# Rescheduling of the attention period's stream elements and of the post-attention steps (output projection, norm, router) across ACT, DVE, Pool and PE

A Trainium2 kernel in raw Bass, reviewed for correctness before it was run.

## The reference

~~~python
import numpy as np
import jax
import jax.numpy as jnp
def _softmax(x, axis=-1):
    return jax.nn.softmax(x, axis=axis)
def _gelu(x):
    return jax.nn.gelu(x, approximate=True)
def _silu(x):
    return jax.nn.silu(x)
def _sigmoid(x):
    return jax.nn.sigmoid(x)
def _layernorm(x, axis=-1, eps=1e-05):
    m = jnp.mean(x, axis=axis, keepdims=True)
    v = jnp.var(x, axis=axis, keepdims=True)
    return (x - m) / jnp.sqrt(v + eps)
def _scatter_add(tgt, idx, src, axis=0):
    return tgt.at[idx].add(src)
def _segment_sum(src, seg, n):
    return jax.ops.segment_sum(src, seg, n)
kernel_name = 'mk_seq_preln_d1_jaxref_r8_5d24b1'
def setup_inputs(seed: int=0):
    np.random.seed(seed)
    _w = jnp.asarray
    def _L0_attn_setup():
        import jax, jax.numpy as jnp
        import numpy as np
        import math
        B, N, D = (2, 512, 128)
        NUM_LAYERS = 12
        INIT_RANGE = 0.02
        key = jax.random.key(seed)
        k1, k2 = jax.random.split(key)
        hidden_states = jax.random.normal(k1, (B, N, D), dtype=jnp.float32)
        std = INIT_RANGE / math.sqrt(2.0 * NUM_LAYERS * D)
        queries = jax.random.normal(k2, (D, D), dtype=jnp.float32) * std
        return {'hidden_states': hidden_states, 'queries': queries}
    _L0_attn_in = _L0_attn_setup()
    def _L0_ffn_setup():
        import jax, jax.numpy as jnp
        import numpy as np
        HID = 128
        NH = 16
        NKV = 4
        HD = HID // NH
        E = 8
        TOPK = 2
        FFN = 256
        EPS = 1e-05
        THETA = 10000.0
        def _rmsnorm(x, w):
            var = jnp.mean(x * x, axis=-1, keepdims=True)
            return x * jax.lax.rsqrt(var + EPS) * w
        def _rope_tables(S):
            inv_freq = 1.0 / THETA ** (jnp.arange(0, HD, 2, dtype=jnp.float32) / HD)
            freqs = jnp.arange(S, dtype=jnp.float32)[:, None] * inv_freq[None, :]
            emb = jnp.concatenate([freqs, freqs], axis=-1)
            return (jnp.cos(emb), jnp.sin(emb))
        def _apply_rope(t, cos, sin):
            t1, t2 = jnp.split(t, 2, axis=-1)
            rot = jnp.concatenate([-t2, t1], axis=-1)
            return t * cos[None, :, None, :] + rot * sin[None, :, None, :]
        key = jax.random.key(seed)
        ks = jax.random.split(key, 6)
        B, S = (1, 256)
        x = jax.random.normal(ks[0], (B, S, HID), dtype=jnp.float32)
        wqkv = jax.random.normal(ks[1], ((NH + 2 * NKV) * HD, HID), dtype=jnp.float32) * 0.02
        wo = jax.random.normal(ks[2], (HID, NH * HD), dtype=jnp.float32) * 0.02
        gate_w = jax.random.normal(ks[3], (E, HID), dtype=jnp.float32) * 0.02
        w13 = jax.random.normal(ks[4], (E, 2 * FFN, HID), dtype=jnp.float32) * 0.02
        w2 = jax.random.normal(ks[5], (E, HID, FFN), dtype=jnp.float32) * 0.02
        return {'x': x, 'ln1_w': jnp.ones((HID,), jnp.float32), 'ln2_w': jnp.ones((HID,), jnp.float32), 'wqkv': wqkv, 'wo': wo, 'gate_w': gate_w, 'w13': w13, 'w2': w2}
    _L0_ffn_in = _L0_ffn_setup()
    _d = {'L0_attn_hidden_states': _L0_attn_in['hidden_states'], 'L0_attn_queries': _L0_attn_in['queries'], 'L0_ffn_ln1_w': _L0_ffn_in['ln1_w'], 'L0_ffn_ln2_w': _L0_ffn_in['ln2_w'], 'L0_ffn_wqkv': _L0_ffn_in['wqkv'], 'L0_ffn_wo': _L0_ffn_in['wo'], 'L0_ffn_gate_w': _L0_ffn_in['gate_w'], 'L0_ffn_w13': _L0_ffn_in['w13'], 'L0_ffn_w2': _L0_ffn_in['w2']}
    _x0 = _d['L0_attn_hidden_states']
    _d['L0_attn_hidden_states'] = jax.random.normal(jax.random.fold_in(jax.random.key(seed), 1), (2, 1024, 128), dtype=_x0.dtype)
    del _x0
    return _d
def reference(L0_attn_hidden_states, L0_attn_queries, L0_ffn_ln1_w, L0_ffn_ln2_w, L0_ffn_wqkv, L0_ffn_wo, L0_ffn_gate_w, L0_ffn_w13, L0_ffn_w2):
    def _L0_attn_ref(hidden_states, queries):
        import jax, jax.numpy as jnp
        import numpy as np
        import math
        B, N, D = (2, 512, 128)
        NUM_LAYERS = 12
        INIT_RANGE = 0.02
        q = jnp.einsum('bnd,ed->bne', hidden_states, queries)
        pre_attn = jnp.einsum('bne,bme->bnm', q, hidden_states)
        attention = jnp.einsum('bnm,bmd->bnd', pre_attn, hidden_states)
        return attention
    def _L0_ffn_ref(x, ln1_w, ln2_w, wqkv, wo, gate_w, w13, w2):
        import jax, jax.numpy as jnp
        import numpy as np
        HID = 128
        NH = 16
        NKV = 4
        HD = HID // NH
        E = 8
        TOPK = 2
        FFN = 256
        EPS = 1e-05
        THETA = 10000.0
        def _rmsnorm(x, w):
            var = jnp.mean(x * x, axis=-1, keepdims=True)
            return x * jax.lax.rsqrt(var + EPS) * w
        def _rope_tables(S):
            inv_freq = 1.0 / THETA ** (jnp.arange(0, HD, 2, dtype=jnp.float32) / HD)
            freqs = jnp.arange(S, dtype=jnp.float32)[:, None] * inv_freq[None, :]
            emb = jnp.concatenate([freqs, freqs], axis=-1)
            return (jnp.cos(emb), jnp.sin(emb))
        def _apply_rope(t, cos, sin):
            t1, t2 = jnp.split(t, 2, axis=-1)
            rot = jnp.concatenate([-t2, t1], axis=-1)
            return t * cos[None, :, None, :] + rot * sin[None, :, None, :]
        B, S, _ = x.shape
        h = _rmsnorm(x, ln1_w)
        qkv = jnp.einsum('bsh,oh->bso', h, wqkv)
        q = qkv[..., :NH * HD].reshape(B, S, NH, HD)
        k = qkv[..., NH * HD:(NH + NKV) * HD].reshape(B, S, NKV, HD)
        v = qkv[..., (NH + NKV) * HD:].reshape(B, S, NKV, HD)
        cos, sin = _rope_tables(S)
        q = _apply_rope(q, cos, sin)
        k = _apply_rope(k, cos, sin)
        groups = NH // NKV
        k = jnp.repeat(k, groups, axis=2)
        v = jnp.repeat(v, groups, axis=2)
        scale = HD ** (-0.5)
        scores = jnp.einsum('bqhd,bkhd->bhqk', q, k) * scale
        causal = jnp.tril(jnp.ones((S, S), dtype=bool))
        scores = jnp.where(causal[None, None], scores, jnp.finfo(scores.dtype).min)
        probs = jax.nn.softmax(scores, axis=-1)
        attn = jnp.einsum('bhqk,bkhd->bqhd', probs, v).reshape(B, S, NH * HD)
        x = x + jnp.einsum('bso,ho->bsh', attn, wo)
        h = _rmsnorm(x, ln2_w).reshape(-1, HID)
        T = h.shape[0]
        logits = jnp.einsum('th,eh->te', h, gate_w)
        rprobs = jax.nn.softmax(logits.astype(jnp.float32), axis=-1)
        topw, topi = jax.lax.top_k(rprobs, TOPK)
        topw = topw / jnp.sum(topw, axis=-1, keepdims=True)
        wfull = jnp.zeros((T, E), jnp.float32).at[jnp.arange(T)[:, None], topi].set(topw)
        wfull = wfull.astype(h.dtype)
        out = jnp.zeros((T, HID), h.dtype)
        for e in range(E):
            w1 = w13[e, :FFN]
            w3 = w13[e, FFN:]
            g = jax.nn.silu(h @ w1.T) * (h @ w3.T)
            out = out + jnp.einsum('tf,hf->th', g, w2[e]) * wfull[:, e:e + 1]
        return x + out.reshape(B, S, HID)
    x = L0_attn_hidden_states
    x = x + _L0_attn_ref(_layernorm(x, axis=-1), L0_attn_queries)
    x = x + _L0_ffn_ref(_layernorm(x, axis=-1), L0_ffn_ln1_w, L0_ffn_ln2_w, L0_ffn_wqkv, L0_ffn_wo, L0_ffn_gate_w, L0_ffn_w13, L0_ffn_w2)
    return x
_drawn_inputs = setup_inputs
def setup_inputs(seed=0):
    import zlib
    import numpy as np
    out = dict(_drawn_inputs(seed))
    spreads = {'L0_ffn_ln1_w': (1.0, 0.6), 'L0_ffn_ln2_w': (1.0, 0.6)}
    factors = {'L0_ffn_wqkv': 8.0,
     'L0_ffn_wo': 8.0,
     'L0_ffn_gate_w': 8.0,
     'L0_ffn_w13': 8.0,
     'L0_ffn_w2': 8.0}
    for name, (base, spread) in spreads.items():
        noise = np.random.default_rng([zlib.crc32(name.encode()), seed]).standard_normal(out[name].shape)
        drawn = base * np.exp(spread * noise) if base else spread * noise
        out[name] = jnp.asarray(drawn.astype(out[name].dtype))
    for name, factor in factors.items():
        out[name] = (out[name] * factor).astype(out[name].dtype)
    return out
~~~

## The kernel before

This version passed the check below.

Parts that the change does not touch are left out, as marked.

~~~python
import concourse.bass as bass
from concourse import mybir
from contextlib import ExitStack
P = 128
B, S, HID = 2, 1024, 128
NH, NKV, HD = 16, 4, 8
REP = NH // NKV
E, FFN = 8, 256
EPS = 1e-5
T = S // P
C2 = 512
NC_ = S // C2
TC = C2 // P
NG = B * NKV
QK0, RQ0, K0, RK0, V0 = 0, 128, 256, 288, 320
WQK = 352
MASKED = -3.0e38
S_UNITS = []
for _i in range(T):
    for _k0, _nb in ((0, min(_i + 1, TC)), (TC, _i + 1 - TC)):
        if _nb > 0:
            _per = TC // _nb if _nb < 3 else 1
            for _h in range(0, REP, _per):
                S_UNITS.append((_i, _k0, _nb, list(range(_h, _h + _per))))
N_LOW = sum(1 for u in S_UNITS if u[0] < TC)
STREAM = [("s", u) for u in S_UNITS]
for _pos, _what in ((2, ("t", 1)), (14, ("o", 1)), (N_LOW + 6, ("t", 0)), (32, ("o", 0))):
    STREAM.insert(_pos, _what)
NSB = 3
NE = len(STREAM)
assert NE % NSB == 0
T1, T0, O1, O0 = (STREAM.index(x) for x in (("t", 1), ("t", 0), ("o", 1), ("o", 0)))
UNIT_OF = [sum(1 for x in STREAM[:e] if x[0] == "s") for e in range(NE)]
def issued(n, e):
    if STREAM[e][0] == "s":
        return n < NG
    if e == T0:
        return n < NG
    return n >= {T1: 1, O0: 1, O1: 2}[e] and (n < NG + (2 if e == O1 else 1))
_ORDER = [(n, e) for n in range(NG + 2) for e in range(NE) if issued(n, e)]
TAIL = _ORDER.index((NG, T1))
def idx(n, e):
    return _ORDER.index((n, e)) if isinstance(n, int) else n * NE - 4 + e
def bank_no(n, e):
    if isinstance(n, int):
        return NSB - 1 if n >= NG else idx(n, e) % NSB
    return (e - 4) % NSB
assert all(idx(n, e) == n * NE - 4 + e for n in (2, 5, NG - 1) for e in range(NE))
SLOTS = [(c, j) for c in range(NC_) for j in range(TC * (c + 1))]
NS = len(SLOTS)
NU = 2 * NS
NPB = 6
LAG = 2
def slot_cols(c, j):
    q0 = max(0, (j - TC * c) * P)
    return q0, C2 - q0
DIAG = [j >= TC * c for c, j in SLOTS]
MASK_NO = [2 * sum(DIAG[:s]) for s in range(NS)]
NMASK = 2 * sum(DIAG)
def period_items():
    main = []
    for s, (c, j) in enumerate(SLOTS):
        w = slot_cols(c, j)[1] / C2
        main += [(0.45 * w, ("st", s, 0)), (0.45 * w, ("st", s, 1)),
                 (0.92 * slot_cols(*SLOTS[(s - LAG) % NS])[1] / C2, ("pv", s))]
    cols = [x[1][2] * len(x[1][3]) * P / C2 if x[0] == "s" else 0.3 if x[0] == "t" else 1.2 for x in STREAM]
    on_pe = [0.22 * c + (0.15 if x[0] == "s" else 0) for c, x in zip(cols, STREAM)]
    on_dve = [0.54 * c + 0.13 for c in cols]
    total, read = sum(m[0] for m in main), sum(on_dve)
    items, e, pe_t, dve_t, done, main_done = [], 0, 0.0, 0.0, [], 0.0
    for k, (cost, item) in enumerate(main):
        while e < NE and (e < NSB or done[e - NSB] + 0.1 <= pe_t) \
                and sum(on_dve[:e]) / read <= (main_done + 0.5 * cost) / total + 0.02:
            items.append(("e", e))
            pe_t += on_pe[e]
            dve_t = max(dve_t, pe_t + 0.1) + on_dve[e]
            done.append(dve_t)
            e += 1
        items.append(item)
        pe_t += cost
        main_done += cost
    return items + [("e", k) for k in range(e, NE)]
ITEMS = period_items()
LAGD = 3
def build_program(nc, x_in, queries, ln1, ln2, wqk, wo_t, gate_t, w13_t, w2_t,
                  cos_q, sin_q, cos_k, sin_k, out):
    F, FR, BF = mybir.dt.float32, mybir.dt.float32r, mybir.dt.bfloat16
    ALU, ACT, AX = mybir.AluOpType, mybir.ActivationFunctionType, mybir.AxisListType
    ctx = ExitStack()
    with ctx:
        def sb(name, shape, dt=F, scope=ctx):
            return scope.enter_context(nc.sbuf_tensor(name, shape, dt))
        def sem(name):
            return ctx.enter_context(nc.semaphore(name))
        q_scr = nc.dram_tensor("q_scr", [NG * REP, 2, HD, S], F, kind="Internal").ap()
        k_scr = nc.dram_tensor("k_scr", [4, NG * HD, S], F, kind="Internal").ap()
        g_scr = nc.dram_tensor("g_scr", [E, B * S], F, kind="Internal").ap()
        x = sb("x", [P, B * T, HID])
        y = sb("y", [P, B * T, HID])
        otok = sb("otok", [P, T, NG, 32])
        w13h, w13l = sb("w13h", [P, E, 2 * FFN], FR), sb("w13l", [P, E, 2 * FFN], FR)
        w2h, w2l = sb("w2h", [P, E, 2, HID], FR), sb("w2l", [P, E, 2, HID], FR)
        qmat = sb("qmat", [P, HID])
        ln1c, ln2c = sb("ln1c", [P, 1]), sb("ln2c", [P, 1])
        wqk_sb = sb("wqk_sb", [P, WQK])
        wo_sb = sb("wo_sb", [P, HID])
        gate_sb = sb("gate_sb", [P, E])
        ident = sb("ident", [P, P])
        ident_bf, mask_bf = sb("ident_bf", [P, P], BF), sb("mask_bf", [P, P], BF)
        tick = sb("tick", [P, 2])
        tri = sb("tri", [P, E, E])
        v_all = sb("v_all", [P, NG, T, 32])
        warm = sb("warm", [P, 1])
        m_half = sb("m_half", [P, T])
        stats = sb("stats", [P, B * T, 6])
        mv = sb("mv", [P, B * T, 2])
        var_t = sb("var_t", [P, B, 2, T])
        rstd = sb("rstd", [P, B, 2, T])
        rms = sb("rms", [P, B * T])
        gate_w = sb("gate_w", [P, B * T, E])
        mx = sb("mx", [P, NC_, TC, REP])
        mx2 = sb("mx2", [P, TC, REP])
        neg = sb("neg", [P, NC_, REP, 2, TC])
        m_rows = [sb(f"m_rows{c}", [32, P]) for c in range(NC_)]
        o_sb = [sb(f"o_sb{c}", [P, C2]) for c in range(NC_)]
        o_rec = [sb(f"o_rec{c}", [P, TC, REP]) for c in range(NC_)]
        s_ab = ExitStack()
        w13r, w2r = sb("w13r", [P, E, 2 * FFN], F, s_ab), sb("w2r", [P, E, 2, HID], F, s_ab)
        sk_stk = [sb(f"sk_stk{i}", [P, REP, S], FR, s_ab) for i in range(2)]
        s_a = ExitStack()
        h_a, ht_a, g_sb, m_sb, q_hi, q_lo, k_hi, k_lo = [], [], [], [], [], [], [], []
        for b in range(B):
            h_a.append(sb(f"h_a{b}", [P, T, HID], F, s_a))
            ht_a.append(sb(f"ht_a{b}", [P, S], F, s_a))
            g_sb.append(sb(f"g_sb{b}", [P, HID], F, s_a))
            m_sb.append(sb(f"m_sb{b}", [P, HID], F, s_a))
            q_hi.append(sb(f"q_hi{b}", [P, S], FR, s_a))
            q_lo.append(sb(f"q_lo{b}", [P, S], FR, s_a))
            k_hi.append(sb(f"k_hi{b}", [64, C2], FR, s_a))
            k_lo.append(sb(f"k_lo{b}", [64, C2], FR, s_a))
            if b == 0:
                cq, sq = sb("cq", [P, S], F, s_a), sb("sq", [P, S], F, s_a)
                ck, sk = sb("ck", [64, C2], F, s_a), sb("sk", [64, C2], F, s_a)
                t_cos = [sb(f"t_cos{i}", [P, C2], F, s_a) for i in range(2)]
                t_sin = sb("t_sin", [P, C2], F, s_a)
        s_a.close()
        s_b = ExitStack()
        sq_stk = [sb(f"sq_stk{i}", [P, S], FR, s_b) for i in range(2)]
        tq_stk, tk_stk, v_stk = [], [], []
        for i in range(2):
            tq_stk.append([sb(f"tq_stk{i}{t}", [P, S], FR, s_b) for t in range(2)])
            tk_stk.append(sb(f"tk_stk{i}", [P, S], FR, s_b))
# ... lines 153 to 161 left out
        stats2, mv2 = sb("stats2", [P, T, 6], F, s_c), sb("mv2", [P, T, 2], F, s_c)
        lg, ex = sb("lg", [P, T, E], F, s_c), sb("ex", [P, T, E], F, s_c)
        cmp1, cmp2 = sb("cmp1", [P, T, E, E], F, s_c), sb("cmp2", [P, T, E, E], F, s_c)
        r8 = sb("r8", [P, 2, T], F, s_c)
        gate_wt = [sb(f"gate_wt{b}", [E, S], F, s_c) for b in range(B)]
        wbc = [sb(f"wbc{i}", [P, C2], F, s_c) for i in range(4)]
        silu = [sb(f"silu{i}", [P, C2], F, s_c) for i in range(2)]
        sw = [sb(f"sw{i}", [P, C2], F, s_c) for i in range(2)]
        gg = [sb(f"gg{i}", [P, C2], F, s_c) for i in range(2)]
        gh = [sb(f"gh{i}", [P, C2], FR, s_c) for i in range(4)]
        gl = [sb(f"gl{i}", [P, C2], FR, s_c) for i in range(4)]
        out_t = sb("out_t", [P, C2], F, s_c)
        s_c.close()
        bank = [ctx.enter_context(nc.psum_tensor(f"bank{i}", [P, C2], F)) for i in range(2)]
        pair = [ctx.enter_context(nc.psum_tensor(f"pair{i}", [P, 2, C2], F)) for i in range(2)]
        obank = [ctx.enter_context(nc.psum_tensor(f"obank{i}", [P, C2], F)) for i in range(2)]
        BK = [bank[0][:, :], bank[1][:, :], pair[0][:, 0, :], pair[0][:, 1, :],
              pair[1][:, 0, :], pair[1][:, 1, :], obank[0][:, :], obank[1][:, :]]
        ld_x = [sem(f"ld_x{b}") for b in range(B)]
        ld_w = sem("ld_w")
        ld_rope = sem("ld_rope")
        ld_moe = sem("ld_moe")
        cst = sem("cst")
        zeroed = sem("zeroed")
        vq = sem("vq")
        a_var = sem("a_var")
        a_std = sem("a_std")
        a_h = sem("a_h")
        a_tr = sem("a_tr")
        a_ht = sem("a_ht")
        a_g, a_gs = sem("a_g"), sem("a_gs")
        a_m, a_ms = sem("a_m"), sem("a_ms")
        a_att, a_x1 = sem("a_att"), sem("a_x1")
        a_qk = [sem(f"a_qk{b}") for b in range(B)]
        a_v, a_vs = sem("a_v"), sem("a_vs")
        a_mul = sem("a_mul")
        a_sum = sem("a_sum")
        a_hi = sem("a_hi")
        a_lo = sem("a_lo")
        scr_q = [sem(f"scr_q{b}") for b in range(B)]
        scr_k = [sem(f"scr_k{b}") for b in range(B)]
        w_hi, w_lo = sem("w_hi"), sem("w_lo")
        ld_s = [sem(f"ld_s{i}") for i in range(2)]
        ld_t = [sem(f"ld_t{i}") for i in range(2)]
        s_ready, s_free = sem("s_ready"), sem("s_free")
        m_neg = sem("m_neg")
        n_hi, n_mx = sem("n_hi"), sem("n_mx")
        n_rc = sem("n_rc")
        ld_m = [[sem(f"ld_m{c}{i}") for i in range(2)] for c in range(NC_)]
        t_done = sem("t_done")
        e_done = sem("e_done")
        k_done = sem("k_done")
        pv_done = sem("pv_done")
        o_cp = sem("o_cp")
        c_tr, c_cp = sem("c_tr"), sem("c_cp")
        c_wo, c_h = sem("c_wo"), sem("c_h")
        c_var, c_rms = sem("c_var"), sem("c_rms")
        c_lg = sem("c_lg")
        c_sh, c_ex = sem("c_sh"), sem("c_ex")
        c_hi, c_lo, c_w = sem("c_hi"), sem("c_lo"), sem("c_w")
        c_gt, c_gc = sem("c_gt"), sem("c_gc")
        cv = sem("cv")
        gw_st = sem("gw_st")
        ld_b = [sem(f"ld_b{i}") for i in range(4)]
        d_a, d_u = sem("d_a"), sem("d_u")
        d_s, d_sw, d_g = sem("d_s"), sem("d_sw"), sem("d_g")
        d_hi, d_lo = sem("d_hi"), sem("d_lo")
        d_dn = sem("d_dn")
        d_o, d_tr = sem("d_o"), sem("d_tr")
        d_x = sem("d_x")
        d_acc = sem("d_acc")
        st = sem("st")
        block = ctx.enter_context(nc.Block())
        out_v = out.rearrange("b (t p) d -> (b t) p d", p=P)
        x_v = x_in.rearrange("b (t p) d -> b p t d", p=P)
        K_DONE = Q_DONE = 16 * 2 * NC_
        S_BANKS = [BK[0], BK[1], BK[7]]
        o_acc = obank[0]
        XA = [(BK[0], BK[1], BK[6], BK[7]), (BK[2], BK[3], BK[4], BK[5])]
        BANKS_C = [(BK[0], BK[1]), (BK[3], BK[5])]
        C_AT = {"act": ((3, 11, 15), (4, 15, 19)),
                "dve": ((2, 2, 3, 3, 3, 4, 4, 6, 6, 7, 8, 8, 8, 8, 8, 8, 10, 10),
                        (6, 7, 8, 9, 10, 12, 13, 16, 17, 18, 20, 21, 22, 23, 24, 25, 28, 29)),
                "root": (3, 10), "pe": ((1, 2, 5, 6, 9), (3, 5, 14, 17, 27))}
        def stage_c(engine, steps, b, at):
            for i, f in enumerate(steps):
                if C_AT[engine][b][i] == at:
                    f(b, BANKS_C[b])
        @block.sync
        def _(sp):
            sp.dma_start(x[:, 0:T, :], x_v[0]).then_inc(ld_x[0], 16)
            for dst, src in ((qmat[:, :], queries), (ln1c[:, :], ln1), (ln2c[:, :], ln2),
                             (wqk_sb[:, :], wqk), (wo_sb[:, :], wo_t), (gate_sb[:, :], gate_t)):
                sp.dma_start(dst, src).then_inc(ld_w, 16)
            sp.dma_start(x[:, T:2 * T, :], x_v[1]).then_inc(ld_x[1], 16)
            for dst, src in ((cq, cos_q), (sq, sin_q), (ck, cos_k), (sk, sin_k)):
                sp.dma_start(dst[:, :], src).then_inc(ld_rope, 16)
            sp.dma_start(w13r[:, :, :], w13_t.rearrange("e h f -> h e f")).then_inc(ld_moe, 16)
            sp.dma_start(w2r[:, :, :, :],
                         w2_t.rearrange("e (t p) h -> p e t h", p=P)).then_inc(ld_moe, 16)
            def write_k(b):
                sp.wait_ge(a_hi, 3 * b + 1)
                sp.wait_ge(a_lo, 3 * b + 1)
                rows_ = NKV * HD
                kv = k_scr.rearrange("(s r) m n -> m s r n", r=2)[rows_ * b:rows_ * (b + 1)]
                for s, part in enumerate((k_hi[b], k_lo[b])):
                    for c in range(NC_):
                        sp.dma_start(kv[:, s, :, C2 * c:C2 * (c + 1)],
                                     part[32 * c:32 * (c + 1), :].bitcast(F).unsqueeze(1)
                                     .broadcast_to([32, 2, C2])).then_inc(scr_k[b], 16)
            def write_q(b, c):
                sp.wait_ge(a_hi, 3 * b + 2 + c)
                sp.wait_ge(a_lo, 3 * b + 2 + c)
                for s, part in enumerate((q_hi[b], q_lo[b])):
                    sp.dma_start(q_scr[NKV * REP * b:NKV * REP * (b + 1), s, :, C2 * c:C2 * (c + 1)],
                                 part[:, C2 * c:C2 * (c + 1)].bitcast(F)).then_inc(scr_q[b], 16)
            def q_rows(n, r):
                return q_scr[bass.ds(REP * n + r, 1), :, :, :].rearrange("h s d n -> h (s d n)") \
                    .broadcast_to([2, 2 * HD * S])
            def k_rows(n):
                return k_scr[:, bass.ds(HD * n, HD), :]
            def load_sk(n, par):
                for r in range(REP):
                    sp.dma_start(sk_stk[par][32 * r:32 * (r + 1), r, :].bitcast(F), k_rows(n)).then_inc(ld_s[par], 16)
            def load_sq(n, par):
                for r in range(REP):
                    sp.dma_start(sq_stk[par][32 * r:32 * (r + 1), :].bitcast(F), q_rows(n, r)).then_inc(ld_s[par], 16)
            def load_t(n, par):
                for t in range(2):
                    for j in range(2):
                        r = 2 * t + j
                        sp.dma_start(tq_stk[par][t][64 * j:64 * j + 32, :].bitcast(F),
                                     q_rows(n, r)).then_inc(ld_t[par], 16)
                for j in range(2):
                    sp.dma_start(tk_stk[par][64 * j:64 * j + 32, :].bitcast(F),
                                 k_rows(n)).then_inc(ld_t[par], 16)
                sp.dma_start(v_stk[par][:, :, :].rearrange("p t n -> p (t n)"),
                             v_all[:, bass.ds(n, 1), :, :].rearrange("p g t n -> p (g t n)")).then_inc(ld_t[par], 16)
            def load_m(n, c, par):
                sp.wait_ge(s_free, idx(n, T0) + 1 if c == 0 else idx(n + 1, T1) + 1)
                for r in range(REP):
                    j = r % 2
                    sp.dma_start(
                        tq_stk[par][r // 2][64 * j + 32:64 * j + 34, C2 * c:C2 * (c + 1)].bitcast(F)
                        .rearrange("p (i n) -> p i n", i=TC),
                        m_rows[c][8 * r:8 * (r + 1), :]).then_inc(ld_m[c][par], 16)
            def next_t(n, par):
                if isinstance(n, int) and n == 0:
                    for sem_, count in ((scr_k[1], K_DONE), (scr_q[1], Q_DONE), (a_vs, B)):
                        sp.wait_ge(sem_, count)
                else:
                    sp.wait_ge(pv_done, NS * n)
                load_t(n + 1, 1 - par)
            def period(n, par, s_next=True, t_next=True, m_next=True):
                load_m(n, 1, par)
                if isinstance(n, int) and n == 0:
                    next_t(n, par)
                if s_next:
                    sp.wait_ge(s_ready, idx(n, NE - 1) + 1)
                    load_sk(n + 2, par)
                    load_sq(n + 2, par)
                if t_next and not (isinstance(n, int) and n == 0):
                    next_t(n, par)
                if m_next:
# ... lines 326 to 376 left out
        def _(pool):
# ... lines 378 to 426 left out
            def period(n, last=False):
                for s, (c, j) in enumerate(SLOTS):
                    if not DIAG[s]:
                        continue
                    for t in range(2):
# ... lines 432 to 437 left out
                        pool.affine_select(out=blk, in_=blk, compare_op=ALU.is_ge, fill=0.0, base=0,
                                           pattern=[[0, 2], [1, P]], channel_multiplier=-1).then_inc(k_done, 1)
                        if last and v == 2 * C_AT["root"][0] + 1:
                            c_root(0)
            def c_root(b):
                pool.wait_ge(c_var, b + 1)
                r = rms[:, T * b:T * (b + 1)]
                pool.tensor_tensor(r, r, m_half[:, :], ALU.pow).then_inc(c_rms, 1)
            period(0)
            with pool.Fori(1, NG - 1) as n:
                period(n)
            period(NG - 1, last=True)
            def chunk(ch, first=False):
                for m in range(2 * E):
                    pool.wait_ge(d_hi, 2 * E * ch + m + 1)
                    if not (first and m < 4):
                        pool.wait_ge(d_dn, 2 * E * ch + m - 3)
                    pool.tensor_tensor(gl[m % 4][:, :], gg[m % 2][:, :], gh[m % 4][:, :].bitcast(F),
                                       ALU.subtract).then_inc(d_lo, 1)
                    if first and m == C_AT["root"][1]:
                        c_root(1)
            chunk(0, first=True)
            with pool.Fori(1, B * NC_) as ch:
                chunk(ch)
        @block.scalar
        def _(act):
            def copy_t(b, n, banks, scale=None):
                for c in range(NC_):
                    act.wait_ge(a_tr, 2 * n + c + 1)
                    dst = ht_a[b][:, C2 * c:C2 * (c + 1)]
                    if scale is None:
                        act.copy(dst, banks[c]).then_inc(a_ht, 1)
                    else:
                        act.activation(dst, banks[c], ACT.Copy, scale=scale).then_inc(a_ht, 1)
            act.wait_ge(cst, 1)
            act.activation(warm[:, :], warm[:, :], ACT.Sqrt)
            def root(b, n):
                act.wait_ge(a_var, n)
                act.activation(var_t[:, b, :, :], var_t[:, b, :, :], ACT.Sqrt).then_inc(a_std, 1)
            root(0, 1)
            for b in range(B):
                X = XA[b]
                if b == 1:
                    root(0, 3)
                act.wait_ge(a_g, b + 1)
                act.copy(g_sb[b][:, :], X[0][:, 0:HID]).then_inc(a_gs, 1)
                if b == 0:
                    root(1, 2)
                copy_t(b, b, X[1:3])
                act.wait_ge(a_m, b + 1)
                act.copy(m_sb[b][:, :], X[3][:, 0:HID]).then_inc(a_ms, 1)
            copy_t(0, B, XA[0][2:4], ln1c[:, 0:1])
            root(1, 4)
            copy_t(1, B + 1, XA[1][2:4], ln1c[:, 0:1])
            for b in range(B):
                act.wait_ge(a_sum, 3 * b + 1)
                act.copy(k_hi[b][:, :], t_cos[(3 * b) % 2][0:64, :]).then_inc(a_hi, 1)
                act.wait_ge(a_sum, 3 * b + 2)
                act.copy(q_hi[b][:, 0:C2], t_cos[(3 * b + 1) % 2][:, :]).then_inc(a_hi, 1)
                act.wait_ge(a_sum, 3 * b + 3)
                act.copy(q_hi[b][:, C2:S], t_cos[(3 * b + 2) % 2][:, :]).then_inc(a_hi, 1)
                act.wait_ge(a_v, b + 1)
                act.wait_ge(cst, 13)
                act.copy(v_all[:, NKV * b:NKV * (b + 1), :, 0:HD].rearrange("p g t d -> p t g d"),
                         XA[b][0][:, 0:T * NKV * HD].rearrange("p (t g d) -> p t g d", t=T, g=NKV)
                         ).then_inc(a_vs, 1)
            act.wait_ge(ld_moe, 32)
            act.copy(w2h[:, :, :, :], w2r[:, :, :, :]).then_inc(w_hi, 1)
            for i in range(2):
                e0, e1 = i * E // 2, (i + 1) * E // 2
                act.copy(w13h[:, e0:e1, :], w13r[:, e0:e1, :]).then_inc(w_hi, 1)
            for sem_, count in ((scr_k[1], K_DONE), (scr_q[1], Q_DONE)):
                act.wait_ge(sem_, count)
            def o_copy(n, c):
                act.wait_ge(pv_done, NS * n + (TC if c == 0 else NS))
                if not (isinstance(n, int) and n == 0):
                    act.wait_ge(s_ready, idx(n, O0) + 1 if c == 0 else idx(n + 1, O1) + 1)
                act.copy(o_sb[c][:, :], o_acc[:, :]).then_inc(o_cp, 1)
            def c_ot(b, X):
                for c in range(NC_):
                    act.wait_ge(c_tr, 4 * b + c + 1)
                    act.copy(ot[b][:, C2 * c:C2 * (c + 1)], X[c]).then_inc(c_cp, 1)
            def c_h2t(b, X):
                for c in range(NC_):
                    cs = slice(S * b + C2 * c, S * b + C2 * (c + 1))
                    act.wait_ge(c_tr, 4 * b + 2 + c + 1)
                    act.activation(h2t[:, cs], X[c], ACT.Copy, scale=ln2c[:, 0:1]).then_inc(c_cp, 1)
                    act.activation(h2h[:, cs], X[c], ACT.Copy, scale=ln2c[:, 0:1]).then_inc(c_hi, 1)
            def c_exp(b, X):
                act.wait_ge(c_sh, b + 1)
                act.activation(ex[:, :, :], lg[:, :, :], ACT.Exp).then_inc(c_ex, 1)
            C_STEPS = [c_ot, c_h2t, c_exp]
            def period(n, first=False, last=False):
                for v in range(NU):
                    c, j = SLOTS[v // 2]
                    w = slot_cols(c, j)[1]
                    act.wait_ge(t_done, NU * n + v + 1)
                    if not (first and v < NPB):
                        act.wait_ge(pv_done, NS * n + (v - NPB) // 2 + 1)
                    act.activation(pt[:, v % NPB, :, 0:w], pair[v % 2][:, :, 0:w], ACT.Exp).then_inc(e_done, 1)
                    if v == 2 * LAG - 1 and not first:
                        o_copy(n - 1, 1)
                    if v == 2 * (TC + LAG) - 1:
                        o_copy(n, 0)
                    if last:
                        stage_c("act", C_STEPS, 0, v)
            period(0, first=True)
            with act.Fori(1, NG - 1) as n:
                period(n)
            period(NG - 1, last=True)
            o_copy(NG - 1, 1)
            def finish():
                act.copy(out_t[:, :], obank[0][:, :]).then_inc(d_o, 1)
            def hi_part(ch, m, first):
                act.wait_ge(d_g, 2 * E * ch + m + 1)
                if not (first and m < 4):
                    act.wait_ge(d_dn, 2 * E * ch + m - 3)
                act.copy(gh[m % 4][:, :], gg[m % 2][:, :]).then_inc(d_hi, 1)
            def chunk(ch, first=False):
                for m in range(2 * E):
                    if m == LAGD and not first:
                        act.wait_ge(d_dn, 2 * E * ch)
                        finish()
                    act.wait_ge(d_a, 2 * E * ch + m + 1)
                    if not (first and m < 2):
                        act.wait_ge(d_sw, 2 * E * ch + m - 1)
                    act.activation(silu[m % 2][:, :], bank[m % 2][:, :], ACT.Silu).then_inc(d_s, 1)
                    if m:
                        hi_part(ch, m - 1, first)
                    if isinstance(ch, int):
                        stage_c("act", C_STEPS, 1, 2 * E * ch + m)
                hi_part(ch, 2 * E - 1, False)
            chunk(0, first=True)
            chunk(1)
            with act.Fori(2, B * NC_) as ch:
                chunk(ch)
            act.wait_ge(d_dn, 2 * E * B * NC_)
            finish()
        @block.vector
        def _(dve):
            steps = [0]
            def link(ins):
                steps[0] += 1
                ins.then_inc(vq, 1)
                dve.wait_ge(vq, steps[0])
            def variance(b):
                for i in range(T * b, T * (b + 1)):
                    last = dve.bn_stats(stats[:, i, :], x[:, i, :])
                link(last)
                for i in range(T * b, T * (b + 1)):
                    last = dve.bn_aggr(mv[:, i, :], stats[:, i, :])
                link(last)
                dve.tensor_scalar(var_t[:, b, 0, :], mv[:, bt[b], 1], EPS, None, ALU.add)
                dve.tensor_scalar(var_t[:, b, 1, :], mv[:, bt[b], 1], 1.0 + EPS, EPS * EPS,
                                  ALU.mult, ALU.add).then_inc(a_var, 1)
            def inverse(b, n):
                dve.wait_ge(a_std, n)
                link(dve.reciprocal(rstd[:, b, :, :], var_t[:, b, :, :]))
            def normalise(b, dst, which, ready=None):
                for i in range(T):
                    k = T * b + i
                    last = dve.tensor_scalar(dst(i), x[:, k, :], mv[:, k, 0:1],
                                             rstd[:, b, which, i:i + 1], ALU.subtract, ALU.mult)
                    if ready is not None and i % TC == TC - 1:
                        last.then_inc(ready, 1)
            bt = [slice(T * b, T * (b + 1)) for b in range(B)]
            for b in range(B):
                dve.wait_ge(ld_x[b], 16)
                variance(b)
                inverse(b, b + 1)
                normalise(b, lambda i: h_a[b][:, i, :], 0, a_h)
            for b in range(B):
# ... lines 610 to 619 left out
            for n in range(3 * B):
                b, i = n // 3, n % 3
                X = XA[b]
# ... lines 623 to 643 left out
            def element(n, half, par, e, no, bk):
# ... lines 645 to 647 left out
                if kind == "s":
# ... lines 649 to 654 left out
                    if UNIT_OF[e] == N_LOW - 1:
                        dve.wait_ge(s_free, no + 1)
                        negate(n, 0)
                    if e == NE - 1:
                        dve.wait_ge(s_free, no + 1)
                        dve.tensor_tensor(mx[:, 1, :, :], mx[:, 1, :, :], mx2[:, :, :], ALU.max).then_inc(n_mx, 1)
# ... lines 661 to 685 left out
            def c_x2(c):
                def step(b, X):
                    dve.wait_ge(c_wo, 2 * b + c + 1)
                    ys = y[:, T * b + TC * c:T * b + TC * (c + 1), :].rearrange("p t d -> p (t d)")
                    c_link(dve.tensor_tensor(ys, ys, X[c], ALU.add))
                return step
            def c_stats(c):
                def step(b, X):
                    for i in range(TC * c, TC * (c + 1)):
                        last = dve.bn_stats(stats2[:, i, :], y[:, T * b + i, :])
                    c_link(last)
                return step
            def c_ms(b, X):
                for i in range(T):
# ... lines 700 to 704 left out
            def c_norm(c):
                def step(b, X):
                    dve.wait_ge(c_rms, b + 1)
                    for i in range(TC * c, TC * (c + 1)):
                        k = T * b + i
                        last = dve.tensor_scalar(h2[:, k, :], y[:, k, :], rms[:, k:k + 1], None, ALU.mult)
                    last.then_inc(c_h, 1)
                return step
            def c_lo_part(c):
                def step(b, X):
                    bs = slice(S * b + C2 * c, S * b + C2 * (c + 1))
                    dve.wait_ge(c_hi, 2 * b + c + 1)
                    dve.tensor_tensor(h2l[:, bs], h2t[:, bs], h2h[:, bs].bitcast(F),
                                      ALU.subtract).then_inc(c_lo, 1)
                return step
            def c_shift(b, X):
                dve.wait_ge(c_lg, b + 1)
# ... lines 722 to 745 left out
            def c_gate_rows(c):
                def step(b, X):
                    dve.wait_ge(c_gt, 2 * b + c + 1)
                    dve.tensor_copy(gate_wt[b][:, C2 * c:C2 * (c + 1)], X[c][0:E, :]).then_inc(c_gc, 1)
                return step
            C_STEPS = [c_x2(0), c_x2(1), c_stats(0), c_stats(1), c_ms, c_norm(0), c_norm(1),
                       c_lo_part(0), c_lo_part(1), c_shift, c_greater, c_equal, c_before, c_either,
                       c_rank, c_top2, c_gate_rows(0), c_gate_rows(1)]
            def period(n, half, par, last=False, first=False):
                for k, item in enumerate(ITEMS):
# ... lines 756 to 759 left out
                    if item[0] == "e":
                        e = item[1]
                        if not isinstance(n, int) or issued(n + 1, e):
                            element(n + 1, half + par, 1 - par, e, idx(n + 1, e), bank_no(n + 1, e))
                    elif last and item[0] == "st" and item[2] == 1:
                        stage_c("dve", C_STEPS, 0, item[1])
            for e in range(NE):
                if issued(0, e):
                    element(0, 0, 0, e, idx(0, e), bank_no(0, e))
# ... lines 769 to 780 left out
            def chunk(ch, first=False):
                for m in range(2 * E):
# ... lines 783 to 798 left out
                    if isinstance(ch, int):
                        stage_c("dve", C_STEPS, 1, 2 * E * ch + m)
            chunk(0, first=True)
            chunk(1)
# ... lines 803 to 806 left out
        def _(pe):
# ... lines 808 to 815 left out
            for b in range(B):
                X = XA[b]
# ... lines 818 to 837 left out
            def project_k(b):
                X = XA[b]
# ... lines 840 to 870 left out
            def element(n, half, par, e, no, bk):
                kind, u = STREAM[e]
                bk = S_BANKS[bk]
                if isinstance(n, int) and n >= NG:
                    pe.wait_ge(s_free, no)
                elif not (isinstance(no, int) and no < NSB):
                    pe.wait_ge(s_free, no - NSB + 1)
                if kind == "s":
                    i, k0, nb, heads = u
# ... lines 880 to 954 left out
            C_STEPS = [c_attn, c_wo_mm, c_h2_tr, c_logits, c_gate_tr]
            def period(n, half, par, first=False, last=False):
                for item in ITEMS:
                    kind, s = item[0], item[1]
                    if kind == "e":
                        if not isinstance(n, int) or issued(n + 1, s):
                            element(n + 1, half + par, 1 - par, s, idx(n + 1, s), bank_no(n + 1, s))
                    elif kind == "st":
# ... lines 963 to 977 left out
                        if last and t == 1:
                            stage_c("pe", C_STEPS, 0, s)
                    elif kind == "pv":
                        if s >= LAG:
# ... lines 982 to 986 left out
                        elif not first:
                            times_v(n - 1, 1 - par, NS - LAG + s)
            for e in range(NE):
                if issued(0, e):
                    element(0, 0, 0, e, idx(0, e), bank_no(0, e))
# ... lines 992 to 1018 left out
            def chunk(ch, first=False):
                for m in range(2 * E):
# ... lines 1021 to 1042 left out
                    if isinstance(ch, int):
                        stage_c("pe", C_STEPS, 1, 2 * E * ch + m)
            chunk(0, first=True)
            chunk(1)
# ... lines 1047 to 1051 left out
            sum_transposes(B * NC_ - 1)
    return nc
_INS = ["L0_attn_hidden_states", "L0_attn_queries", "L0_ffn_ln1_w", "L0_ffn_ln2_w", "L0_ffn_wqkv",
        "L0_ffn_wo", "L0_ffn_gate_w", "L0_ffn_w13", "L0_ffn_w2"]
def _rope_tables():
# ... lines 1057 to 1063 left out
    cq, sq = np.tile(cos * scale, (NH, 1)), np.tile(sin * scale, (NH, 1))
    def halves(a):
        a = np.tile(a, (NKV, 1))
        return np.concatenate([a[:, C2 * c:C2 * (c + 1)] for c in range(NC_)], axis=0)
    return [np.ascontiguousarray(a, dtype=np.float32) for a in (cq, sq, halves(cos), halves(sin))]
def kernel(**inputs):
    import numpy as np
# ... lines 1071 to 1094 left out
    args = [nc.dram_tensor(k, v.shape, mybir.dt.from_np(v.dtype), kind="ExternalInput").ap()
            for k, v in arrays.items()]
    args.append(nc.dram_tensor("result", (B, S, HID), mybir.dt.float32, kind="ExternalOutput").ap())
    build_program(nc, *args)
    r = run_bass_kernel_spmd(nc, [arrays], core_ids=[0])
    return r.results[0]["result"]
~~~

## The change

The change tightens the modelled bank-reuse slack in `period_items`, so that stream elements can be placed slightly earlier between the main matmul items. It also moves the stage C steps of the first batch to later slots of the last attention period, so that no engine waits long for its producer. `c_h2t` is split into two half steps, which lets ACT interleave them with its exponentials. The second batch's tables are adjusted to match.

~~~diff
--- before.py
+++ after.py
@@ -68,9 +68,9 @@
     on_dve = [0.54 * c + 0.13 for c in cols]
     total, read = sum(m[0] for m in main), sum(on_dve)
     items, e, pe_t, dve_t, done, main_done = [], 0, 0.0, 0.0, [], 0.0
     for k, (cost, item) in enumerate(main):
-        while e < NE and (e < NSB or done[e - NSB] + 0.1 <= pe_t) \
+        while e < NE and (e < NSB or done[e - NSB] <= pe_t) \
                 and sum(on_dve[:e]) / read <= (main_done + 0.5 * cost) / total + 0.02:
             items.append(("e", e))
             pe_t += on_pe[e]
             dve_t = max(dve_t, pe_t + 0.1) + on_dve[e]
@@ -238,12 +238,12 @@
         S_BANKS = [BK[0], BK[1], BK[7]]
         o_acc = obank[0]
         XA = [(BK[0], BK[1], BK[6], BK[7]), (BK[2], BK[3], BK[4], BK[5])]
         BANKS_C = [(BK[0], BK[1]), (BK[3], BK[5])]
-        C_AT = {"act": ((3, 11, 15), (4, 15, 19)),
-                "dve": ((2, 2, 3, 3, 3, 4, 4, 6, 6, 7, 8, 8, 8, 8, 8, 8, 10, 10),
-                        (6, 7, 8, 9, 10, 12, 13, 16, 17, 18, 20, 21, 22, 23, 24, 25, 28, 29)),
-                "root": (3, 10), "pe": ((1, 2, 5, 6, 9), (3, 5, 14, 17, 27))}
+        C_AT = {"act": ((3, 13, 14, 18), (4, 15, 16, 19)),
+                "dve": ((4, 4, 4, 4, 4, 5, 5, 7, 7, 8, 9, 9, 9, 9, 9, 9, 10, 10),
+                        (6, 7, 8, 9, 10, 12, 13, 16, 17, 18, 19, 21, 22, 23, 24, 25, 28, 29)),
+                "root": (4, 10), "pe": ((1, 4, 6, 8, 10), (3, 5, 14, 17, 27))}
         def stage_c(engine, steps, b, at):
             for i, f in enumerate(steps):
                 if C_AT[engine][b][i] == at:
                     f(b, BANKS_C[b])
@@ -516,18 +516,19 @@
             def c_ot(b, X):
                 for c in range(NC_):
                     act.wait_ge(c_tr, 4 * b + c + 1)
                     act.copy(ot[b][:, C2 * c:C2 * (c + 1)], X[c]).then_inc(c_cp, 1)
-            def c_h2t(b, X):
-                for c in range(NC_):
+            def c_h2t(c):
+                def step(b, X):
                     cs = slice(S * b + C2 * c, S * b + C2 * (c + 1))
                     act.wait_ge(c_tr, 4 * b + 2 + c + 1)
                     act.activation(h2t[:, cs], X[c], ACT.Copy, scale=ln2c[:, 0:1]).then_inc(c_cp, 1)
                     act.activation(h2h[:, cs], X[c], ACT.Copy, scale=ln2c[:, 0:1]).then_inc(c_hi, 1)
+                return step
             def c_exp(b, X):
                 act.wait_ge(c_sh, b + 1)
                 act.activation(ex[:, :, :], lg[:, :, :], ACT.Exp).then_inc(c_ex, 1)
-            C_STEPS = [c_ot, c_h2t, c_exp]
+            C_STEPS = [c_ot, c_h2t(0), c_h2t(1), c_exp]
             def period(n, first=False, last=False):
                 for v in range(NU):
                     c, j = SLOTS[v // 2]
                     w = slot_cols(c, j)[1]
~~~

## The check

The check is the build for the chip, then a run in the instruction-level simulator with its race detector on. The run must end, and the outputs must be finite and agree with the reference within bounds. The ways it can end:

A. it passes
B. a data race: two accesses to the same memory (SBUF, PSUM or DRAM) that nothing orders, a PSUM bank conflict among them
C. a semaphore race: a wait that different increments can meet, or an increment or clear that is not ordered with a wait and can change what the wait sees
D. deadlock or hang: instructions wait on each other for ever, whether the build finds the cycle, the simulator stops, or the run times out
E. NaN or inf turns up in an output or on the way
F. wrong values: finite, but they differ from the reference by more than the check allows
G. a read of memory that was never written or still holds another tile's data, or an access out of bounds
H. the build refuses the kernel: no space, an operand or instruction that the hardware rules do not allow, or a check of the builder such as low-precision accumulation
I. the chip stops the program with an error

## The review, before the run

**Table shapes.** The new `act` tuples have four entries for the four ACT steps. The `dve` tuples still have 18 and the `pe` tuples 5. No index runs off the end.

**Split of `c_h2t`.** Each half keeps its wait `c_tr >= 4b + 2 + c + 1`, its `c_cp` increment and its `c_hi` increment. Totals and order are unchanged. `C_STEPS` calls the factory with 0 and 1, so `c` is bound correctly.

**`period_items`.** Dropping `+ 0.1` only moves elements between main items. PE and DVE walk the same `ITEMS` and guard bank reuse with `s_free` and `s_ready`. The order of elements, and therefore `idx` and `bank_no`, is unchanged. This looks safe.

**Batch 0 chain in the last period, by slot.**
- PE runs `c_attn` after slot 1, and ACT runs `c_ot` at v=3, which is slot 1, t=1.
- PE runs `c_wo_mm` after slot 4. DVE runs `c_x2`, `c_stats` and `c_ms` at slot 4.
- Pool should run `c_root(0)` at slot 4.
- DVE runs `c_norm` at slot 5, and PE runs `c_h2_tr` after slot 6.
- ACT runs `c_h2t` at v=13 and 14, and DVE runs `c_lo_part` at slot 7.

On paper each consumer follows its producer. The Pool link needs its own check.

**Least trusted place: `"root": (4, 10)` against Pool's loop.** Pool's `period` does not visit every slot. It has `if not DIAG[s]: continue`, and the call sits inside that body: `if last and v == 2 * C_AT["root"][0] + 1: c_root(0)`.

`DIAG = [j >= TC * c for c, j in SLOTS]` with TC=4:
- Slots 0–3 are (0,0) to (0,3) and are true.
- Slots 4–7 are (1,0) to (1,3) and are false.
- Slots 8–11 are (1,4) to (1,7) and are true.

The definition of `v` is in omitted lines. ACT's numbering, and the form `2 * slot + 1`, point to `v = 2*s + t`. Pool then sees v = 0..7 and 16..23. The old target was 2·3+1 = 7, which is slot 3, t=1, a diagonal slot. The new target is 2·4+1 = 9, which is slot 4, t=1, and that slot is skipped. The comparison is never true, so `c_root(0)` is never emitted.

**Consequence.**
- The only visible increment of `c_rms` is in `c_root`. The other call, `c_root(1)`, comes in Pool's `chunk(0, first=True)` at m=10 and waits for `c_var >= 2`.
- DVE reaches `c_norm(0)` at slot 5 and executes `dve.wait_ge(c_rms, b + 1)` with b=0. `c_rms` is 0, so DVE stops. `c_var` stays at 1, because batch 1's `c_ms` lies beyond this point in DVE's program.
- `c_h` is never raised, so PE stops in `c_h2_tr` after slot 6.
- ACT finishes v=13 and then stops in `c_h2t(0)`, waiting for `c_tr >= 3`.
- Pool's next diagonal block is v=16, whose exponential ACT never runs. Pool therefore cannot reach `c_root(1)` either.

If `v` were instead a mask number (`MASK_NO[s] + t`), 9 would mean slot 8, t=1. `c_root(0)` would then need slot 8's exponential, which needs PE past slot 6, which needs `c_norm`. That is a cycle as well.

**Batch 1.** The root at m=10 sits in a plain loop over 16 values, so it is emitted. `c_greater` moves from 20 to 19, the same trip as ACT's `c_exp`. If it needs `c_ex`, ACT gets there after `hi_part` of m=18, which needs `d_g` for m=18. The DVE chunk body is omitted, so this is tight but plausible. The run does not get that far.

**Races and numerics.** The diff removes no wait. The arithmetic is the same, and nothing new is read uninitialised before the stall. The build has no evident reason to object, since an instruction that is never emitted breaks no operand rule.

Chances: A 3%, B 2%, C 1%, D 92%, E 0.5%, F 0.5%, G 0.5%, H 0.4%, I 0.1%.

Forecast: D

## The result

The version deadlocked.

~~~text
DeadlockException: Deadlock detected!
simulate(): machine quiescent with 37 timeline(s) still parked — deadlock:
  core 0 I-1349: parked on SemWait { wait: SyncWait { sync_type: semaphore, id: 152, ant_name: Some("c_tr"), wait_mode: sem_ge_imm, wait_value: Some(3), wait_reg: None }, receive_overhead_ns: 8 }
  core 0 I-1350: parked on DeviceAcquire { device: Engine { engine: Activation, component: WAIT_STAGE }, role: OTHER, parts: DeviceParts { mask: 65535, mode: 0 } }
  core 0 I-1352: parked on DeviceAcquire { device: Engine { engine: Activation, component: WAIT_STAGE }, role: OTHER, parts: DeviceParts { mask: 65535, mode: 0 } }
  core 0 I-2590: parked on SemWait { wait: SyncWait { sync_type: semaphore, id: 157, ant_name: Some("c_rms"), wait_mode: sem_ge_imm, wait_value: Some(1), wait_reg: None }, receive_overhead_ns: 7 }
  core 0 I-2591: parked on DeviceAcquire { device: Engine { engine: DVE, component: WAIT_STAGE }, role: OTHER, parts: DeviceParts { mask: 65535, mode: 0 } }
  core 0 I-2592: parked on DeviceAcquire { device: Engine { engine: DVE, component: WAIT_STAGE }, role: OTHER, parts: DeviceParts { mask: 65535, mode: 0 } }
  core 0 I-2593: parked on DeviceAcquire { device: Engine { engine: DVE, component: WAIT_STAGE }, role: OTHER, parts: DeviceParts { mask: 65535, mode: 0 } }
  core 0 I-2595: parked on DeviceAcquire { device: Engine { engine: DVE, component: WAIT_STAGE }, role: OTHER, parts: DeviceParts { mask: 65535, mode: 0 } }
  core 0 I-2596: parked on DeviceAcquire { device: Engine { engine: DVE, component: WAIT_STAGE }, role: OTHER, parts: DeviceParts { mask: 65535, mode: 0 } }
  core 0 I-2597: parked on DeviceAcquire { device: Engine { engine: DVE, component: WAIT_STAGE }, role: OTHER, parts: DeviceParts { mask: 65535, mode: 0 } }
  core 0 I-2598: parked on DeviceAcquire { device: Engine { engine: DVE, component: WAIT_STAGE }, role: OTHER, parts: DeviceParts { mask: 65535, mode: 0 } }
  core 0 I-2600: parked on DeviceAcquire { device: Engine { engine: DVE, component: WAIT_STAGE }, role: OTHER, parts: DeviceParts { mask: 65535, mode: 0 } }
  core 0 I-2608: parked on DeviceAcquire { device: Engine { engine: DVE, component: ISSUE_QUEUE }, role: OTHER, parts: DeviceParts { mask: 65535, mode: 0 } }
  core 0 I-402: parked on SemWait { wait: SyncWait { sync_type: semaphore, id: 165, ant_name: Some("c_gc"), wait_mode: sem_ge_imm, wait_value: Some(2), wait_reg: None }, receive_overhead_ns: 0 }
  core 0 I-4555: parked on DeviceAcquire { device: Engine { engine: PE, component: WAI
~~~

## The repair

A later version passed the same check. Against the failing version:

~~~diff
--- before.py
+++ after.py
@@ -236,19 +236,19 @@
         x_v = x_in.rearrange("b (t p) d -> b p t d", p=P)
         K_DONE = Q_DONE = 16 * 2 * NC_
         S_BANKS = [BK[0], BK[1], BK[7]]
         o_acc = obank[0]
         XA = [(BK[0], BK[1], BK[6], BK[7]), (BK[2], BK[3], BK[4], BK[5])]
         BANKS_C = [(BK[0], BK[1]), (BK[3], BK[5])]
         C_AT = {"act": ((3, 13, 14, 18), (4, 15, 16, 19)),
                 "dve": ((4, 4, 4, 4, 4, 5, 5, 7, 7, 8, 9, 9, 9, 9, 9, 9, 10, 10),
                         (6, 7, 8, 9, 10, 12, 13, 16, 17, 18, 19, 21, 22, 23, 24, 25, 28, 29)),
-                "root": (4, 10), "pe": ((1, 4, 6, 8, 10), (3, 5, 14, 17, 27))}
+                "root": (3, 10), "pe": ((1, 4, 6, 8, 10), (3, 5, 14, 17, 27))}
         def stage_c(engine, steps, b, at):
             for i, f in enumerate(steps):
                 if C_AT[engine][b][i] == at:
                     f(b, BANKS_C[b])
         @block.sync
         def _(sp):
             sp.dma_start(x[:, 0:T, :], x_v[0]).then_inc(ld_x[0], 16)
             for dst, src in ((qmat[:, :], queries), (ln1c[:, :], ln1), (ln2c[:, :], ln2),
                              (wqk_sb[:, :], wqk), (wo_sb[:, :], wo_t), (gate_sb[:, :], gate_t)):
~~~

## Why

**The line.** The change moved the Pool entry of `C_AT` from `"root": (3, 10)` to `"root": (4, 10)`. Pool uses it in `if last and v == 2 * C_AT["root"][0] + 1:`, so the target for `c_root(0)` went from 7 to 9. That test sits inside a loop that begins `if not DIAG[s]: continue`.

**The arithmetic.** `SLOTS` lists (0,0) to (0,3), then (1,0) to (1,7), as slots 0 to 11. `DIAG = [j >= TC * c for c, j in SLOTS]` with TC=4 is true for slots 0–3 and 8–11, and false for 4–7. Pool's loop body therefore never runs for slot 4. If `v` counts `2 * s + t`, as ACT's loop does, Pool sees 0–7 and 16–23, and 9 never occurs. On that count, no instruction for `c_root(0)` is built.

**Order of events in the last period.**
- DVE's table puts `c_x2`, `c_stats` and `c_ms` at slot 4, and `c_norm(0)` at slot 5. `c_norm(0)` begins with `dve.wait_ge(c_rms, b + 1)`, which is 1 for b=0. This is I-2590, parked on `c_rms` with `wait_value: Some(1)`.
- The only printed increment of `c_rms` is in `c_root`. The remaining call, `c_root(1)`, is later in Pool's order, in `chunk(0, first=True)`. It waits for `c_var` at 2, which batch 1's steps, later in DVE's order, should bring, although the increment of `c_var` is not printed.
- `c_norm` raises `c_h`, so `c_h` stays at 0. PE's `c_h2_tr`, after slot 6, should need it, although its body is not printed.
- ACT's table puts `c_h2t(0)` at v=13, where it waits for `4 * b + 2 + c + 1` = 3 on `c_tr`. This is I-1349.
- I-402 waits for `c_gc` at 2. That count comes from `c_gate_rows`, at DVE slot 10, behind `c_norm(0)`.
- Pool's next work is slot 8. Its blocks should need exponentials that ACT issues after v=13, although the wait is not printed.

**The repair.** Its only change is `"root": (3, 10)`. The target is 7 again, which is slot 3, t=1, a block Pool does visit. Pool now issues its last mask of slots 0–3 and then waits in `c_root(0)` for `c_var`. DVE can reach `c_ms` at slot 4 without any mask from slots 8–11 of that period, so Pool is released, `c_rms` reaches 1, and `c_norm(0)` proceeds at slot 5. This brings the increment before the work that depends on it, so it is a cure and not a silencing.

**Not at fault.** The removed `+ 0.1` in `period_items`, the split of `c_h2t`, and the new `act`, `dve` and `pe` tuples all stay in the version that passed.

**Not settled.** Pool's definition of `v` is left out. If it were a mask number, 9 would mean slot 8, t=1. `c_root(0)` would then exist, but behind an exponential that ACT issues only after `c_h2t(0)`. That closes a cycle through PE and DVE with the same parked waits, and the same edit would break it. The tool text ends before any Pool wait and before the semaphore PE waits for, so it does not choose between the two.

## On a chip

It would hang on a chip as well: in the printed code `c_rms` has no increment that can come before DVE's wait, whatever the timing. This rests on the code and on the Trainium skill's page "Debugging Trainium Hangs", which names unsatisfiable semaphore waits as a cause of hangs and describes them ending in an execution timeout.

## The review in hindsight

The review was right, and the step that decided it was to expand `DIAG` slot by slot and compare the new target 9 with the values Pool actually visits, instead of reading `"root"` as a slot that every engine walks. It then followed `c_rms` to `c_norm`, and predicted ACT's stop at `c_tr >= 3` and DVE's stop on `c_rms` at 0. Both appear in the tool's text as I-1349 and I-2590.

It also kept the second reading of `v` open and showed that it deadlocks too, which the evidence still does not separate. Its remaining doubt, `c_greater` at 19 in the same trip as `c_exp`, is closed by the repaired version, which keeps that entry and passes. No real flaw stands out.

## What to carry to other kernels

When a step is placed by matching a loop counter against a table, list the counter values the loop really produces, with every `continue` applied, and check that each target is among them. A target that never matches raises no error in such a test; the step is simply absent, and the semaphore it should raise stays short. When a schedule shared by several engines is shifted by a slot, redo this for each engine, since one may skip slots that the others visit.
